# A change to a kernel

A Trainium2 kernel in raw Bass. Each change is traced through the code before it is run; then its result is given, and at the end why.

## The inputs

From the reference program:

~~~python
kernel_name = 'mk_gnn_ffn_d2_gnn_r8_6d3f58'
~~~

The reference program's inputs, by name, type and shape:

~~~text
x: float32 [1250, 512]
src: int32 [41250]
dst: int32 [41250]
edge_attr_512: float32 [41250, 512]
L0_gnn_Wm: float32 [512, 512]
L0_gnn_bm: float32 [512]
L0_gnn_Wu: float32 [512, 1024]
L0_gnn_bu: float32 [512]
L0_gnn_gamma: float32 [512]
L0_gnn_beta: float32 [512]
L0_ffn_router_w: float32 [8, 512]
L0_ffn_w1_all: float32 [8, 256, 512]
L0_ffn_b1_all: float32 [8, 256]
L0_ffn_w2_all: float32 [8, 512, 256]
L0_ffn_b2_all: float32 [8, 512]
L1_gnn_eps: float32 []
L1_gnn_W1: float32 [512, 1024]
L1_gnn_b1: float32 [1024]
L1_gnn_g1: float32 [1024]
L1_gnn_be1: float32 [1024]
L1_gnn_W2: float32 [1024, 512]
L1_gnn_b2: float32 [512]
L1_gnn_g2: float32 [512]
L1_gnn_be2: float32 [512]
L1_ffn_gfc1_w: float32 [512, 512]
L1_ffn_gfc1_b: float32 [512]
L1_ffn_gfc2_w: float32 [8, 512]
L1_ffn_gfc2_b: float32 [8]
L1_ffn_W1: float32 [256, 512]
L1_ffn_b1: float32 [256]
L1_ffn_W2: float32 [512, 256]
L1_ffn_b2: float32 [512]
L1_ffn_ln_g: float32 [512]
L1_ffn_ln_b: float32 [512]
L1_ffn_tv_W1: float32 [8, 256, 512]
L1_ffn_tv_b1: float32 [8, 256]
L1_ffn_tv_W2: float32 [8, 512, 256]
L1_ffn_tv_b2: float32 [8, 512]
L1_ffn_tv_ln_g: float32 [8, 512]
L1_ffn_tv_ln_b: float32 [8, 512]
~~~

## The kernel

This version passes the check below. Parts that the changes do not touch are left out, as marked.

~~~python
from contextlib import ExitStack
import concourse.bass as bass
from concourse import mybir
F32 = mybir.dt.float32
F32R = mybir.dt.float32r
F16 = mybir.dt.float16
BF16 = mybir.dt.bfloat16
I32 = mybir.dt.int32
U32 = mybir.dt.uint32
ALU = mybir.AluOpType
ACT = mybir.ActivationFunctionType
AX = mybir.AxisListType.X
P = 128
NODES, D, EDGES = 1250, 512, 41250
TILES, TP = 10, 125
KT = D // P
GROUP = 4
X_LOADS = 3
SLOTS = 3
WIN = 20
BATCHES = -(-EDGES // (GROUP * P))
TABLE = BATCHES + 7
ROWS_IN = BATCHES + SLOTS
NPAD = 1280
SRC_PAD = 1250
QSTEP = 2000
STEPS = 64
VISITS_MAX = (BATCHES * STEPS + 2) // SLOTS
HOT = 32
SIDE = 26
MAIN = 112
TO_INT = 12582912.0
EXPERTS, FF = 8, 256
HID = 1024
EPS = 1e-5
MERGE = 0.03
COLS = [(0, 417), (417, 417), (834, 416)]
NC3 = len(COLS)
ADDED_LAST = 2
SPANS = [(0, 500), (500, 500), (1000, 250)]
F32R_SAFE = 2048
PASSES = ([[(f, q) for q in range(3) for f in (0, 1)], [(f, q) for q in range(3) for f in (2, 3)]],
          [[(f, q) for q in range(3) for f in (0, 1)] + [(2, 0), (2, 1)], [(2, 2), (3, 0), (3, 1), (3, 2)]])
PARTS_OF = ([(0, 256), (256, 256)], [(0, 384), (256, 256)])
PART_SLOTS, LEAD = (8, 5), (5, 3)
CONVERT = ("dve", "act", "dve", "pool", "pool", "pool", "pool", "pool", "pool", "pool")
BANKS = 8
CHUNK = 384
SUB = CHUNK // P
PARTS = -(-NODES // CHUNK)
COLUMNS = EXPERTS * PARTS * SUB
SPARE_COLUMNS = COLUMNS + PARTS * SUB
PICKS = 2 * TILES
PICK_ROWS = P * (1 + PICKS)
CHUNKS_MAX = EXPERTS + (2 * NODES - EXPERTS) // CHUNK
W1_COLS = KT * FF + 2
GROUPS = [(range(0, 3), 5, 6), (range(3, 6), 8, 9), (range(6, 9), 11, 12), (range(9, 10), 12, 12)]
LAG, RING = 2, 3
JOINT_AT, ROW_AT, OWN_AT, OWN = 6, 6 + KT * KT, 6 + KT * KT + KT, KT + 1
VEC = {}
# ... lines 61 to 65 left out
NVEC = _at
# ... lines 67 to 78 left out
    last = len(GROUPS) - 1
# ... lines 80 to 88 left out
def h3_jobs():
    jobs = []
    hidden = [("gate_hidden", o, c) for c in range(NC3) for o in range(KT)]
    for t in range(TILES):
        jobs.append(("h3_T", t))
        if t + BANKS < TILES:
            jobs.append(("gin_T", t + BANKS))
        if hidden and (COLS[hidden[0][2]][0] + COLS[hidden[0][2]][1] - 1) // TP <= t:
            jobs.append(hidden.pop(0))
    return jobs + hidden
def norm_calls():
    calls = [("h0", t) for t in range(TILES)]
    for t in range(TILES):
        calls += [("update", t), ("x1", t)]
    calls += [("x2", t) for t in range(TILES)] + [("up", h) for h in range(8)] + [("down", h) for h in range(KT)]
    calls += [("x3", t) for t in range(TILES)] + [("y", t) for t in range(TILES)]
    return {call: n for n, call in enumerate(calls)}
def gnn_ffn_kernel(nc, a, out, counts, picked_rows, expert_rows):
    job_number = psum_jobs()
    norm_number = norm_calls()
    with ExitStack() as ctx:
        def sb(name, shape, dt=F32):
            return ctx.enter_context(nc.sbuf_tensor(name, shape, dt))
        def sem(name):
            return ctx.enter_context(nc.semaphore(name))
        XR = sb("X", [P, TILES * D])
        HR = sb("H", [P, TILES, D])
        H = HR[0:TP, :, :]
        HT = sb("HT", [P, KT, NODES])
        with nc.sbuf_tensor("AT", [P, TILES * NPAD], F32R) as AT:
            pass
        late = sb("late", [P, TILES * NPAD])
        U = sb("U", [P, 8 * NODES])
        W = sb("W", [P, 8192])
        rows = sb("rows", [P, 3, D])
        with nc.sbuf_tensor("hi", [P, GROUP, D], F32R) as hi, nc.sbuf_tensor("lo", [P, GROUP, D], F32R) as lo:
# ... lines 125 to 131 left out
        ATX = late[0:TP, :].rearrange("p (s n) -> p s n", s=TILES)
        def view(region, at, parts, *shape):
            n = 1
            for s in shape:
                n *= s
            v = region[0:parts, at:at + n]
            if len(shape) == 2:
                return v.rearrange("p (a b) -> p a b", a=shape[0])
            return v
        X = view(XR, 0, TP, TILES, D)
        ZT = view(U, 0, P, KT, NPAD)
        UP = KT * NPAD
        def slot_view(region, at, n, s):
            return region[:, at + s * n:at + (s + 1) * n]
# ... lines 146 to 151 left out
        NT = TABLE * GROUP
# ... lines 153 to 171 left out
        def route(at, *shape):
            return view(W, 7396 + at, TP, *shape)
# ... lines 174 to 207 left out
        UT = view(U, 0, P, 8, NODES)
# ... lines 209 to 238 left out
        ffn_hidden = view(U, 0, P, 2, NODES)
        hi_flat, lo_flat = (v[:, :, :].rearrange("p a d -> p (a d)") for v in (hi, lo))
        def part_view(flat, layer, k):
            room, width = PARTS_OF[layer][0][1], PARTS_OF[layer][k // TILES][1]
            at = k % PART_SLOTS[layer] * room
            return flat[0:TP, at:at + width]
        psum = [ctx.enter_context(nc.psum_tensor(f"psum{b}", [P, 512], F32)) for b in range(BANKS)]
# ... lines 246 to 254 left out
        zeros = sb("zeros", [P, D], BF16)
# ... lines 256 to 277 left out
        def Q(t):
            return job_number[t]
# ... lines 280 to 303 left out
        index_ready, listed = sem("index_ready"), sem("listed")
        passed = sem("passed")
        chunks_ready = sem("chunks_ready")
        tok_in = [sem(f"tok_landed{s}") for s in range(2)]
# ... lines 308 to 315 left out
        gathered = [sem(f"gathered{t}") for t in range(TILES)]
# ... lines 317 to 340 left out
            def __init__(self, eng, with_base=False):
                self.eng = eng
                self.batch, self.step, self.steps, self.more = (
                    eng.alloc_register(n) for n in ("batch", "step", "steps", "more"))
                eng.reg_mov(self.batch, 0)
                eng.reg_mov(self.step, 0)
                self.load()
            def at(self):
                return self.eng.snap(self.batch, min_val=0, max_val=ROWS_IN - 1)
            def load(self):
                self.eng.reg_load(self.steps, rng[0:1, bass.ds(self.at(), 1)])
            def advance(self):
                eng = self.eng
                eng.reg_add(self.step, self.step, 1)
                eng.reg_sub(self.more, self.steps, self.step)
                eng.reg_alu(self.more, self.more, 1, ALU.min)
                eng.reg_mul(self.step, self.step, self.more)
                eng.reg_add(self.batch, self.batch, 1)
                eng.reg_sub(self.batch, self.batch, self.more)
                self.load()
        def rounds(eng):
            eng.wait_ge(rng_ready, 1)
            return eng.value_load(rng[0:1, TABLE:TABLE + 1], min_val=BATCHES // SLOTS, max_val=VISITS_MAX)
        def wait_converted(eng, s):
            eng.wait_ge(converted[CONVERT[s]], CONVERT[0:s + 1].count(CONVERT[s]))
        def in_place(s):
            return AT3[:, s, 0:NODES], ATX[:, s, 0:NODES]
        class Chunk:
            def __init__(self, eng, name):
                self.eng = eng
                self.expert, self.part, self.parts, self.more = (
                    eng.alloc_register(f"{name}_{n}") for n in ("expert", "part", "parts", "more"))
                eng.reg_mov(self.expert, 0)
                eng.reg_mov(self.part, 0)
                self.load()
            def load(self):
                at = self.eng.snap(self.expert, min_val=0, max_val=EXPERTS + 8)
                self.eng.reg_load(self.parts, moe_n[0:1, bass.ds(at, 1)])
            def column(self):
                eng = self.eng
                eng.reg_alu(self.more, self.expert, EXPERTS, ALU.min)
                eng.reg_mul(self.more, self.more, PARTS)
                eng.reg_add(self.more, self.more, self.part)
                return eng.snap(eng.snap(self.more, min_val=0, max_val=SPARE_COLUMNS // SUB - 1) * SUB)
            def weights(self):
                eng = self.eng
                eng.reg_alu(self.more, self.expert, EXPERTS - 1, ALU.min)
                return eng.snap(self.more, min_val=0, max_val=EXPERTS - 1)
            def advance(self):
                eng = self.eng
                eng.reg_add(self.part, self.part, 1)
                eng.reg_sub(self.more, self.parts, self.part)
                eng.reg_alu(self.more, self.more, 1, ALU.min)
                eng.reg_mul(self.part, self.part, self.more)
                eng.reg_add(self.expert, self.expert, 1)
                eng.reg_sub(self.expert, self.expert, self.more)
                self.load()
        def chunk_rounds(eng):
            eng.wait_ge(chunks_ready, 1)
            return eng.value_load(moe_n[0:1, EXPERTS + 11:EXPERTS + 12], min_val=EXPERTS // 2 - 1, max_val=CHUNKS_MAX // 2 - 1)
        def full(eng, job, loops=0):
            n = Q(job)
            eng.wait_ge(bank_full[n % BANKS], loops + (n // BANKS + 1))
        def emptied(eng, job):
            n = Q(job)
            eng.wait_ge(bank_free[n % BANKS], n // BANKS + 1)
        def spans_under(c, w, spans):
            return [q for q, (c0, w0) in enumerate(spans) if c0 < c + w and c < c0 + w0]
        def bank(job):
            return psum[Q(job) % BANKS]
        def frees(ins, job):
            ins.then_inc(bank_free[Q(job) % BANKS], 1)
        def tile(ap, t):
            return ap[:, :, t * TP:(t + 1) * TP]
        def slot_reader(layer, k):
            if k >= PART_SLOTS[layer]:
                return layer * 2 * TILES + k - PART_SLOTS[layer] + 1
            return layer * 2 * TILES
        block = ctx.enter_context(nc.Block())
        @block.sync
        def _(sp):
            def load_rows(s, first):
                sp.dma_start(edge_rows[s], a["edge_attr"][bass.ds(first, GROUP * P), :]
                             .rearrange("(p j) d -> p (j d)", j=GROUP)).then_inc(rows_landed[s], 16)
# ... lines 425 to 428 left out
            def load_x(to):
                for t in range(0, TILES, GROUP):
                    sp.dma_start(to[:, t:min(t + GROUP, TILES), :], a["x"][:, t:min(t + GROUP, TILES), :]).then_inc(x_in, 16)
# ... lines 432 to 435 left out
            def one_round(i):
                for s in range(SLOTS):
                    if not (isinstance(i, int) and i == 0):
                        sp.wait_ge(sums_full[s], i)
                    if not (isinstance(i, int) and i == 0 and s == 0):
                        load_rows(s, sp.snap(place.at() * (GROUP * P)))
                    place.advance()
# ... lines 443 to 471 left out
            sp.dma_start(expert_rows[P:PICK_ROWS, :].rearrange("(m p) d -> m p d", p=P)[:, TP:P, :].rearrange("m p (h d) -> m (p h) d", h=2),
                         zeros[0:PICKS, :].bitcast(F32).unsqueeze(1).broadcast_to([PICKS, 2 * (P - TP), D // 2])).then_inc(pads_set, 16)
            def by_pick(rows):
                return rows[P:PICK_ROWS, :].rearrange("(k t p) d -> t p k d", k=2, t=TILES)
            def load_weights(s, e):
                sp.dma_start(moe_w1[s], a["moe_w1"][bass.ds(e, 1), :, :].rearrange("e p n -> p (e n)")).then_inc(moe_in[s], 16)
                sp.dma_start(moe_b2[s], a["moe_b2"][bass.ds(e, 1), :].broadcast_to([P, D])).then_inc(moe_in[s], 16)
                sp.dma_start(moe_w2[s], a["moe_w2"][bass.ds(e, 1), :, :, :].rearrange("e p k f -> p (e k) f")).then_inc(moe_in[s], 16)
# ... lines 480 to 500 left out
            for t in range(TILES):
                sp.dma_start(back[t], by_pick(expert_rows)[t]).then_inc(gathered[t], 16)
            sp.wait_ge(h2_ready, TILES)
            sp.dma_start(w1, a["w1"]).then_inc(landed["w1"], 16)
# ... lines 505 to 524 left out
        def _(pl):
# ... lines 526 to 531 left out
            pl.iota(step_base, pattern=[[WIN, STEPS]], base=0, channel_multiplier=0,
                    allow_small_or_imprecise_dtypes=True).then_inc(consts, 1)
            pl.iota(iota_src, pattern=[[1, TP]], base=0, channel_multiplier=0,
                    allow_small_or_imprecise_dtypes=True).then_inc(consts, 1)
            pl.iota(iota_key, pattern=[[QSTEP, TILES], [1, WIN]], base=0, channel_multiplier=0,
                    allow_small_or_imprecise_dtypes=True).then_inc(consts, 1)
            pl.iota(iota_dst, pattern=[[1, HOT]], base=0, channel_multiplier=0,
                    allow_small_or_imprecise_dtypes=True).then_inc(consts, 1)
            pl.iota(iota8[:, :], pattern=[[1, EXPERTS]], base=0, channel_multiplier=0,
                    allow_small_or_imprecise_dtypes=True).then_inc(consts, 1)
            pl.memset(tri[:, :], 1.0).then_inc(pool, 1)
            pl.memset(ones_b[:, :], 1.0).then_inc(pool, 1)
# ... lines 544 to 547 left out
            pl.iota(pick_row, pattern=[[P, PICKS]], base=P, channel_multiplier=1,
                    allow_small_or_imprecise_dtypes=True).then_inc(consts, 1)
            pl.iota(chunk_steps, pattern=[[CHUNK, 4]], base=0, channel_multiplier=0,
                    allow_small_or_imprecise_dtypes=True).then_inc(consts, 1)
            pl.wait_ge(vec_in, 32)
            pl.tensor_scalar(eps1, eps_in, 1.0, None, ALU.add).then_inc(pool, 1)
            def inv_std(name, i):
                pl.wait_ge(var_ready, norm_number[name, i] + 1)
                if name in ("up", "down"):
                    o, v = ch_rstd, ch_ve
                else:
                    o, v = ln_rs[:, i:i + 1], ln_ve[:, i:i + 1]
                pl.tensor_tensor(o, v, minus_half[0:v.shape[0], :], ALU.pow).then_inc(inv_std_ready, 1)
            def scale_and_shift(name, t):
                inv_std(name, t)
                pl.wait_ge(inv_std_ready, norm_number[name, t] + 1)
                pl.tensor_scalar(ln_nb[:, t:t + 1], ln_mv[:, t, 0:1], ln_rs[:, t:t + 1], -1.0, ALU.mult, ALU.mult).then_inc(shift_ready, 1)
# ... lines 565 to 581 left out
            pl.iota(iota_row, pattern=[[1, P]], base=0, channel_multiplier=0,
                    allow_small_or_imprecise_dtypes=True).then_inc(consts, 1)
            pl.iota(no_row, pattern=[[1, SPARE_COLUMNS]], base=PICK_ROWS, channel_multiplier=0,
                    allow_small_or_imprecise_dtypes=True).then_inc(consts, 1)
            for t in range(TILES):
                inv_std("update", t)
# ... lines 588 to 591 left out
            def take_list(to, table, chunk, count):
                pl.tensor_copy(to, table[:, bass.ds(chunk.column(), SUB)]).then_inc(listed, 1)
                chunk.advance()
                pl.wait_ge(listed, count)
                pl.sem_inc(passed, 1)
            def gather(s, chunk, count):
                take_list(fetch_list[s], row_index, chunk, count)
                for r in range(SUB):
                    pl.indirect_dma_start(tok[s][:, r, :], None, picked_rows[:, :],
                                          bass.IndirectOffsetOnAxis(ap=fetch_list[s][:, r:r + 1], axis=0)).then_inc(tok_in[s], 16)
            rest = chunk_rounds(pl)
            ahead, done = Chunk(pl, "ahead"), Chunk(pl, "done")
            pl.wait_ge(dummy_set, 16)
            pl.wait_ge(h1_stored, 16 * TILES)
            pl.wait_ge(index_ready, 1)
            gather(0, ahead, 1)
            gather(1, ahead, 2)
            pl.wait_ge(index_ready, 2)
            def store(s, i, count):
                for r in range(SUB):
                    n = SUB * s + r
                    pl.wait_ge(moe_copied[n % 2], i * 3 + (n // 2 + 2))
                    if r == 0:
                        take_list(store_list[s], store_index, done, count)
                    else:
                        pl.sem_inc(passed, 1)
                    pl.indirect_dma_start(expert_rows[:, :], bass.IndirectOffsetOnAxis(ap=store_list[s][:, r:r + 1], axis=0),
                                          moe_o[s][:, r, :], None).then_inc(moe_stored[s], 16)
# ... lines 620 to 650 left out
        def _(ac):
# ... lines 652 to 654 left out
            for s in range(TILES):
                nc.scalar.activation(ATX[:, s, :], zeros[0:TP, 0:1].broadcast_to([TP, NPAD]), ACT.Copy).then_inc(zeroed, 1)
            ac.wait_ge(vec_in, 32)
            def normalized(layer, t, src, ready):
                ac.wait_ge(shift_ready, layer * TILES + t + 1)
                nc.scalar.activation(H[:, t, :], src, ACT.Identity, scale=ln_rs[:, t:t + 1],
                                     bias=ln_nb[:, t:t + 1]).then_inc(ready, 1)
            def copy_sums(s, i):
                ac.wait_ge(sums_full[s], i + 1)
                ac.wait_ge(sums_T[s], i + 1)
                nc.scalar.activation(sums[s], psum[s][:, 0:P], ACT.Copy).then_inc(sums_copied[s], 1)
            def split_half(layer, k):
                first, width = PARTS_OF[layer][k // TILES]
                if slot_reader(layer, k) > 0:
                    ac.wait_ge(split_used, slot_reader(layer, k))
                    ac.wait_ge(split_lo, slot_reader(layer, k))
                nc.scalar.activation(part_view(hi_flat, layer, k), H[:, k % TILES, first:first + width], ACT.Copy).then_inc(split_hi, 1)
# ... lines 672 to 732 left out
            def rectify(i):
                for s in range(2):
                    for m in range(2):
                        ac.wait_ge(hid_full[s], i * 2 + (m + 1))
                        nc.scalar.activation(hidden[s][:, m, :], psum[4 + m][:, 0:CHUNK], ACT.Relu,
                                             bias=moe_w1[s][:, KT * FF + m:KT * FF + m + 1]).then_inc(hid_ready[s], 1)
# ... lines 739 to 806 left out
        def _(ve):
# ... lines 808 to 810 left out
            def did(ins):
                steps[0] += 1
                ins.then_inc(dve, 1)
            def settle():
                ve.wait_ge(dve, steps[0])
            def chain(ins):
                did(ins)
                settle()
            def layer_norm_stats(src, t):
                chain(nc.vector.bn_stats(ln_st[:, t, :], src))
                chain(nc.vector.bn_aggr(ln_mv[:, t, :], ln_st[:, t, :]))
                nc.vector.tensor_scalar(ln_ve[:, t:t + 1], ln_mv[:, t, 1:2], EPS, None, ALU.add).then_inc(var_ready, 1)
            def normalize(dst, src, name, t):
                ve.wait_ge(inv_std_ready, norm_number[name, t] + 1)
                return nc.vector.tensor_scalar(dst, src, ln_mv[:, t, 0:1], ln_rs[:, t:t + 1], ALU.subtract, ALU.mult)
# ... lines 826 to 832 left out
            def by_batch(v):
                return v.rearrange("p (b j) -> p b j", j=GROUP)
# ... lines 835 to 885 left out
            def flush(s, i):
                at = ve.snap(window[s], min_val=0, max_val=NODES - 1)
                ve.wait_ge(flushed[s - 1], i + 1 + (s > 0))
                ve.wait_ge(counts_full[s], i + 2)
                into = ATX[:, :, bass.ds(at, WIN)]
                nc.vector.tensor_tensor(into, psum[SLOTS + s][0:TP, 0:TILES * WIN].rearrange("p (q w) -> p q w", q=TILES), into, ALU.add)
                ve.wait_ge(sums_T[s], i + 2)
                into = ZT[:, :, bass.ds(at, WIN)]
                nc.vector.tensor_tensor(into, psum[s][:, P:2 * P].rearrange("p (k w) -> p k w", k=KT)[:, :, 0:WIN], into,
                                        ALU.add).then_inc(flushed[s], 1)
            def one_round(i):
                for s in range(SLOTS):
                    hots((s + 1) % SLOTS, i if s < SLOTS - 1 else i + 1, place)
                    flush(s, i)
# ... lines 900 to 929 left out
            def split_half(layer, k):
                first, width = PARTS_OF[layer][k // TILES]
                if slot_reader(layer, k) > 0:
                    ve.wait_ge(split_used, slot_reader(layer, k))
                ve.wait_ge(split_hi, layer * 2 * TILES + k + 1)
                nc.vector.tensor_tensor(part_view(lo_flat, layer, k), H[:, k % TILES, first:first + width],
                                        part_view(hi_flat, layer, k).bitcast(F32), ALU.subtract).then_inc(split_lo, 1)
# ... lines 937 to 941 left out
            for r in range(2):
                for f, q in PASSES[0][r]:
                    job = ("agg_in", f, q)
                    c, w = SPANS[q]
# ... lines 946 to 956 left out
            def choose(g, ts):
                job = ("router", g)
                full(ve, job)
                logits = bank(job)[0:TP, 0:len(ts) * EXPERTS].rearrange("p (t e) -> p t e", t=len(ts))
                for t in ts:
                    did(nc.vector.max(top_v[:, t, :], logits[:, t - ts[0], :]))
# ... lines 963 to 971 left out
                these = slice(ts[0], ts[-1] + 1)
                e8 = iota8[:, :].unsqueeze(1).broadcast_to([TP, len(ts), EXPERTS])
                chain(nc.vector.tensor_copy(top_f[:, these, :], top_i[:, these, 0:2]))
                for k in range(2):
                    did(nc.vector.tensor_tensor(pick[k][:, these, :], e8, top_f[:, these, k].unsqueeze(2).broadcast_to([TP, len(ts), EXPERTS]),
                                                ALU.is_equal))
                settle()
                nc.vector.tensor_tensor(routed[:, these, :], pick[0][:, these, :], pick[1][:, these, :], ALU.add).then_inc(picked, 1)
            def place(g, ts):
                these = slice(ts[0], ts[-1] + 1)
                job = ("rank", g)
                full(ve, job)
                n = len(ts)
                ranks = bank(job)[0:TP, 0:n * EXPERTS].rearrange("p (t e) -> p t e", t=n)
                if g > 0:
# ... lines 987 to 1004 left out
            def hots_of(g, ts):
                n = len(ts)
                if g == 0:
                    ve.wait_ge(consts, 11)
                for j, (k, t) in enumerate((k, t) for k in range(2) for t in ts):
                    did(nc.vector.tensor_scalar(row_hot[g % 2][j], iota_row, rank_row[:, k, t:t + 1], None, ALU.is_equal))
                    ins = nc.vector.tensor_scalar(column_hot[g % 2][j], iota_row[:, 0:COLUMNS], rank_column[:, k, t:t + 1],
                                                  pick_row[:, k * TILES + t:k * TILES + t + 1], ALU.is_equal, ALU.mult)
                    if j < 2 * n - 1:
                        did(ins)
                    else:
                        ins.then_inc(placed, 1)
            def index(g):
                job = ("index", g)
                full(ve, job)
                settle()
                did(nc.vector.tensor_tensor(column_sum[:, 0:COLUMNS], bank(job)[:, 0:COLUMNS], column_sum[:, 0:COLUMNS], ALU.add))
                ve.wait_ge(dve, steps[0])
                ve.sem_inc(bank_free[Q(job) % BANKS], 1)
# ... lines 1024 to 1026 left out
            for t in range(TILES + LAG):
# ... lines 1028 to 1040 left out
                if 1 <= t <= TILES:
# ... lines 1042 to 1046 left out
                    layer_norm_stats(x, t - 1)
                for g, (ts, routed_at, placed_at) in enumerate(GROUPS):
                    if placed_at + 1 == t:
                        index(g)
                    if placed_at == t:
                        place(g, ts)
# ... lines 1053 to 1055 left out
            def per_node(v):
                return v.unsqueeze(2).broadcast_to([TP, TILES, EXPERTS])
            last = len(GROUPS) - 1
            place(last - 1, GROUPS[last - 1][0])
            choose(last, GROUPS[last][0])
            hots_of(last - 1, GROUPS[last - 1][0])
            place(last, GROUPS[last][0])
            hots_of(last, GROUPS[last][0])
            totals = carry[0:1, :]
            chain(nc.vector.tensor_tensor(chunk_hit, chunk_steps[0:1, :].unsqueeze(1).broadcast_to([1, EXPERTS, 4]),
# ... lines 1066 to 1072 left out
            nc.vector.tensor_scalar(moe_n[:, EXPERTS + 11:EXPERTS + 12], rounds_f, 1.0, None, ALU.subtract).then_inc(chunks_ready, 1)
            index(last - 1)
            index(last)
            settle()
            nc.vector.tensor_copy(row_index, column_sum).then_inc(index_ready, 1)
            chain(nc.vector.scalar_tensor_tensor(out=hole, in0=column_sum, scalar=1.0, in1=no_row, op0=ALU.is_lt, op1=ALU.mult))
            nc.vector.tensor_tensor(store_index, column_sum, hole, ALU.add).then_inc(index_ready, 1)
            did(nc.vector.tensor_copy(rtmp, top_v[:, :, 0]))
            settle()
            nc.vector.tensor_tensor(top_v, top_v, per_node(rtmp), ALU.subtract).then_inc(logits_in, 1)
            rest = chunk_rounds(ve)
            def copy_tokens(s, i):
                for f in range(KT):
                    ve.wait_ge(tok_T[s], i * KT + (f + 1))
                    nc.vector.tensor_copy(tokT[s][:, f, :], psum[f][:, 0:CHUNK]).then_inc(tokT_copied[s], 1)
# ... lines 1088 to 1090 left out
            def copy_out(s, i):
                for r in range(SUB):
                    b = (SUB * s + r) % 2
                    ve.wait_ge(moe_full[b], i * 3 + ((SUB * s + r) // 2 + 1))
                    if r == 0 and not isinstance(i, int):
                        ve.wait_ge(moe_stored[s], i * (16 * SUB))
                    nc.vector.tensor_tensor(moe_o[s][:, r, :], psum[6 + b][:, :], moe_b2[s], ALU.add).then_inc(moe_copied[b], 1)
            def one_round(i):
                for s in range(2):
                    copy_tokens(1 - s, i + s)
                    copy_out(s, i)
# ... lines 1102 to 1118 left out
            for t in range(TILES + 1):
                if t < TILES:
                    ve.wait_ge(gathered[t], 16)
                    for k in range(2):
                        chain(nc.vector.scalar_tensor_tensor(out=X[:, t, :], in0=back[t][0:TP, k, :], scalar=rw[:, k, t:t + 1], in1=X[:, t, :],
# ... lines 1124 to 1165 left out
            def hidden_half(v, m):
                return v.rearrange("p (k f) -> p k f", k=KT)[:, :, m * P:(m + 1) * P]
# ... lines 1168 to 1180 left out
            def residual(t):
                job = ("ffn_out", t)
                full(ve, job)
                ve.wait_ge(bias_done, 2 * t + 2)
                frees(nc.vector.tensor_tensor(H[:, t, :], bank(job)[0:TP, :], H[:, t, :], ALU.add), job)
# ... lines 1186 to 1192 left out
                settle()
                chain(nc.vector.bn_aggr(ln_mv[:, t, :], ln_st[:, t, :]))
                nc.vector.tensor_scalar(ln_ve[:, t:t + 1], ln_mv[:, t, 1:2], EPS, None, ALU.add).then_inc(var_ready, 1)
                nc.vector.scalar_tensor_tensor(out=h, in0=h, scalar=ln_mv[:, t, 0:1], in1=rows[0:TP, 1, :],
                                               op0=ALU.subtract, op1=ALU.mult).then_inc(y_scaled, 1)
            for t in range(TILES - ADDED_LAST, TILES):
                ve.wait_ge(y_ready, t + 1)
                nc.vector.tensor_tensor(X[:, t, :], X[:, t, :], H[:, t, :], ALU.add).then_inc(last_ready, 1)
        @block.tensor
        def _(pe):
            for s in range(SLOTS):
                pe.sem_inc(counts_full[s], 1)
                pe.sem_inc(sums_T[s], 1)
            def take(job, loops=0):
                n = Q(job)
                if n >= BANKS:
                    pe.wait_ge(bank_free[n % BANKS], loops + n // BANKS)
                return psum[n % BANKS]
            def fills(ins, job):
                ins.then_inc(bank_full[Q(job) % BANKS], 1)
            def product(job, out_ap, pairs, loops=0):
                take(job, loops)
                for i, (l, r) in enumerate(pairs):
                    mm = nc.tensor.matmul(out_ap, l, r, start=(i == 0), stop=(i == len(pairs) - 1))
                fills(mm, job)
            pe.wait_ge(consts, 1)
            pe.wait_ge(tables, 1)
            nc.tensor.transpose(psum[0][0:TABLE, 0:P], b_min, ident[:, :])
            nc.tensor.transpose(psum[1][0:TABLE, 0:P], b_max, ident[:, :]).then_inc(table_T, 1)
            pe.wait_ge(tables, 2)
            nc.tensor.matmul(psum[2][:, 0:TABLE], base_wide, ident[0:TABLE, 0:TABLE], start=True, stop=True).then_inc(table_T, 1)
            pe.wait_ge(tables, 3)
            nc.tensor.transpose(psum[3][0:2, 0:TABLE], stat, ident[0:TABLE, 0:TABLE]).then_inc(table_T, 1)
            def beside(v):
                if JOINT_AT <= v < ROW_AT:
                    n, k = divmod(v - JOINT_AT, KT)
                    if v == JOINT_AT:
# ... lines 1230 to 1275 left out
            for i in range(SIDE):
                for s in range(SLOTS):
                    visit(s, i)
                if i == 0:
                    pe.wait_ge(cover_ready, 1)
                    nc.tensor.matmul(psum[7][0:1, 0:BATCHES], ones[0:BATCHES, 0:1], covers, start=True,
                                     stop=True).then_inc(cover_full, 1)
                if 2 <= i <= TILES + 1:
                    t = i - 2
# ... lines 1285 to 1303 left out
            def degrees(left, right):
                b = take(("deg",))
                for s in range(TILES):
                    for q in (1, 2, 0):
                        c, w = SPANS[q]
                        one = left[0:TP, 64 - HOT * q:min(129 - HOT * q, P)]
                        mm = nc.tensor.matmul(b[0:one.shape[-1], 0:w], one, right[:, s, c:c + w],
                                              start=(s == 0 and q == 1), stop=(s == TILES - 1 and q == 0), skip_group_check=True)
                fills(mm, ("deg",))
            def degrees_turned():
                job = ("deg_T",)
                b = take(job)
                emptied(pe, ("deg",))
                for t in range(TILES):
                    q, at = divmod(t, 4)
                    mm = nc.tensor.matmul(b[0:TP, t:t + 1], deg_rows[:, at * TP:(at + 1) * TP],
                                          ident[0:2 * HOT + 1, HOT * q:HOT * q + 1], start=True, stop=True)
                fills(mm, job)
            def counts_product(name, layer, r):
                many = pe.snap(over_reg, min_val=0, max_val=1)
                with pe.If(many == 0):
                    for s in range(TILES):
                        if (layer, r, s) == (0, 1, 2):
                            degrees_turned()
                        n = (layer * 2 + r) * TILES + s
                        if layer == 0 and r == 0:
                            wait_converted(pe, s)
                        for flat, ready in ((hi_flat, split_hi), (lo_flat, split_lo)):
                            pe.wait_ge(ready, n + 1)
                            part = part_view(flat, layer, r * TILES + s)
                            for f, q in sorted(PASSES[layer][r]):
                                c, w = SPANS[q]
                                at = f * P - PARTS_OF[layer][r][0]
                                opens = s == 0 and flat is hi_flat
                                b = take((name, f, q)) if opens else bank((name, f, q))
                                mm = nc.tensor.matmul(b[:, 0:w], part[:, at:at + P],
                                                      AT3[:, s, c:c + w], start=opens, stop=False, skip_group_check=True)
                        mm.then_inc(split_used, 1)
                    if layer == 0 and r == 0:
                        degrees(one_r, AT3)
                with pe.If(many > 0):
                    pe.sem_inc(split_used, TILES)
                    if layer == 0 and r == 0:
                        pe.wait_ge(counts_restored, 16)
                        degrees(one_r[:, :].bitcast(F32), ATX)
                    if layer == 1:
                        pe.wait_ge(h2_ready, TILES)
                    elif r == 1:
                        degrees_turned()
                    for f, q in PASSES[layer][r]:
                        c, w = SPANS[q]
                        b = take((name, f, q))
                        for s in range(TILES):
                            nc.tensor.matmul(b[:, 0:w], H[:, s, f * P:(f + 1) * P],
                                             ATX[:, s, c:c + w], start=(s == 0), stop=False, skip_group_check=True)
            for r in range(2):
                counts_product("agg_in", 0, r)
                for job in (("agg_in", f, q) for f, q in PASSES[0][r]):
                    fills(nc.tensor.matmul(bank(job)[:, 0:1], zeros[:, 0:P], zeros[:, 0:1], start=False, stop=True,
                                           skip_group_check=True), job)
            def transposed(job, t):
                b = take(job)
                for f in range(KT):
                    mm = nc.tensor.transpose(b[:, f * TP:(f + 1) * TP], H[:, t, f * P:(f + 1) * P], ident[0:TP, 0:TP])
                fills(mm, job)
            def route(g, ts):
                job = ("router", g)
                take(job)
                for t in ts:
                    emptied(pe, ("h1_T", t))
                    for k in range(KT):
                        mm = nc.tensor.matmul(bank(job)[0:TP, (t - ts[0]) * EXPERTS:(t - ts[0] + 1) * EXPERTS],
                                              h1T[t][:, k, :], router_w[:, k, :], start=(k == 0), stop=(k == KT - 1))
                fills(mm, job)
            def rank(g, ts):
                n = len(ts)
                pe.wait_ge(picked, g + 1)
                b = take(("rank", g))
                nc.tensor.matmul(b[0:TP, 0:(n + 1) * EXPERTS], zeros[0:TP, 0:TP], zeros[0:TP, 0:(n + 1) * EXPERTS],
                                 start=True, stop=False, skip_group_check=True)
                for j, t in enumerate(ts):
                    nc.tensor.matmul(b[0:TP, j * EXPERTS:(j + 1) * EXPERTS], tri[:, :], routed[:, t, :], start=False, stop=False,
                                     skip_group_check=True)
                    mm = nc.tensor.matmul(b[0:TP, (j + 1) * EXPERTS:(n + 1) * EXPERTS].rearrange("p (t e) -> p t e", e=EXPERTS),
                                          ones_b[:, :], routed[:, t:t + 1, :].broadcast_to([TP, n - j, EXPERTS]),
                                          start=False, stop=(j == n - 1), skip_group_check=True)
                fills(mm, ("rank", g))
            def list_rows(g, ts):
                pe.wait_ge(placed, g + 1)
                b = take(("index", g))
                for j in range(2 * len(ts)):
                    mm = nc.tensor.matmul(b[:, 0:COLUMNS], row_hot[g % 2][j], column_hot[g % 2][j], start=(j == 0),
                                          stop=(j == 2 * len(ts) - 1))
                fills(mm, ("index", g))
            pe.wait_ge(consts, 7)
            for t in range(TILES + LAG):
                if t < TILES:
                    for f in range(KT):
                        emptied(pe, ("agg_in", f, t // 4))
                    job = ("update", t)
                    b = take(job)[0:TP, :]
                    for k in range(KT):
                        mm = nc.tensor.matmul(b.rearrange("p (k c) -> p k c", k=KT), ZT[:, k, t * TP:(t + 1) * TP], joint[k],
                                              start=(k == 0), stop=(k == KT - 1))
                    fills(mm, job)
                for g, (ts, routed_at, placed_at) in enumerate(GROUPS):
                    if routed_at == t:
                        if g == 0:
                            pe.wait_ge(landed["router_w"], 16)
                        route(g, ts)
                for g, (ts, routed_at, placed_at) in enumerate(GROUPS):
                    if placed_at == t:
                        rank(g, ts)
                for g, (ts, routed_at, placed_at) in enumerate(GROUPS):
                    if placed_at + 1 == t:
                        list_rows(g, ts)
                if t >= LAG:
                    pe.wait_ge(h1_ready, t - LAG + 1)
                    transposed(("h1_T", t - LAG), t - LAG)
            last = len(GROUPS) - 1
            rank(last - 1, GROUPS[last - 1][0])
            route(last, GROUPS[last][0])
            rank(last, GROUPS[last][0])
            list_rows(last - 1, GROUPS[last - 1][0])
            list_rows(last, GROUPS[last][0])
            rest = chunk_rounds(pe)
            for g in range(len(GROUPS)):
                emptied(pe, ("rank", g))
                emptied(pe, ("router", g))
                emptied(pe, ("index", g))
            for t in range(TILES):
                emptied(pe, ("h1_T", t))
            def turn(s, i):
                pe.wait_ge(tok_in[s], i * (16 * SUB) + 16 * SUB)
                for f in range(KT):
                    if not (isinstance(i, int) and i == 0 and s == 0):
                        pe.wait_ge(tokT_copied[1 - s], (i + (s - 1)) * KT + (f + 1))
                    for r in range(SUB):
                        mm = nc.tensor.transpose(psum[f][:, r * P:(r + 1) * P], tok[s][:, r, f * P:(f + 1) * P], ident[:, :])
                    mm.then_inc(tok_T[s], 1)
            def hide(s, i):
                pe.wait_ge(moe_in[s], i * 48 + 48)
                pe.wait_ge(tokT_copied[s], i * KT + KT)
                for m in range(2):
                    pe.wait_ge(hid_ready[1 - s], (i + s) * 2 + 1)
                    for k in range(KT):
                        mm = nc.tensor.matmul(psum[4 + m][:, 0:CHUNK], moe_w1[s][:, k * FF + m * P:k * FF + (m + 1) * P],
                                              tokT[s][:, k, :], start=(k == 0), stop=(k == KT - 1))
                    mm.then_inc(hid_full[s], 1)
            def project(s, i):
                pe.wait_ge(hid_ready[s], i * 2 + 3)
                for r in range(SUB):
                    n = SUB * s + r
                    pe.wait_ge(moe_copied[n % 2], i * 3 + (n // 2 + 1))
                    for m in range(2):
                        mm = nc.tensor.matmul(psum[6 + n % 2][:, :], hidden[s][:, m, r * P:(r + 1) * P], moe_w2[s][:, m, :],
                                              start=(m == 0), stop=(m == 1))
                    mm.then_inc(moe_full[n % 2], 1)
            turn(0, 0)
            with pe.Fori(0, rest) as i:
                for s in range(2):
                    hide(s, i)
                    turn(1 - s, i + s)
                    project(s, i)
            hide(0, rest)
            turn(1, rest)
            project(0, rest)
            hide(1, rest)
            project(1, rest)
            pe.wait_ge(moe_drained, 1)
            for r in range(2):
                counts_product("gin", 1, r)
                pe.wait_ge(h2_ready, TILES)
                pe.wait_ge(pool, 7)
                for f, q in PASSES[1][r]:
                    job = ("gin", f, q)
                    c, w = SPANS[q]
                    for i in range(w // TP):
                        t = c // TP + i
                        mm = nc.tensor.matmul(bank(job)[:, i * TP:(i + 1) * TP], H[:, t, f * P:(f + 1) * P],
                                              eyeps, start=False, stop=(i == w // TP - 1), skip_group_check=True)
                    fills(mm, job)
            pe.wait_ge(landed["w1"], 16)
            for h in range(8):
                for q, (c, w) in enumerate(COLS):
                    job = ("up", h, q)
                    if h == 0:
                        for span in spans_under(c, w, SPANS):
                            for f in range(KT):
                                emptied(pe, ("gin", f, span))
                    product(job, bank(job)[:, 0:w],
                            [(w1[:, k, h * P:(h + 1) * P], HT[:, k, c:c + w]) for k in range(KT)])
            pe.wait_ge(landed["w2"], 16)
            early = [("down", o, q) for o in range(2) for q in range(NC3)]
            for ks in (range(7), range(7, 8)):
                pe.wait_ge(up_done, ks[-1] + 1)
                for job in early:
                    _, o, q = job
                    c, w = COLS[q]
                    b = take(job) if ks[0] == 0 else bank(job)
                    for k in ks:
                        mm = nc.tensor.matmul(b[:, 0:w], w2[:, k, o * P:(o + 1) * P], UT[:, k, c:c + w],
                                              start=(k == 0), stop=(k == 7), skip_group_check=True)
                    if ks[-1] == 7:
                        fills(mm, job)
            for o in range(2, KT):
                for q, (c, w) in enumerate(COLS):
                    job = ("down", o, q)
                    product(job, bank(job)[:, 0:w],
                            [(w2[:, k, o * P:(o + 1) * P], UT[:, k, c:c + w]) for k in range(8)])
            def down_T(t, fs):
                for f in fs:
                    mm = nc.tensor.transpose(bank(("gin_T", t))[0:TP, f * P:(f + 1) * P], HT[:, f, t * TP:(t + 1) * TP],
                                             ident[:, :])
                return mm
            pe.wait_ge(down_done, KT - 1)
            for t in range(BANKS):
                take(("gin_T", t))
                down_T(t, range(KT - 1))
            pe.wait_ge(down_done, KT)
            for t in range(BANKS):
                fills(down_T(t, [KT - 1]), ("gin_T", t))
            pe.wait_ge(landed["tv_w1"], 64)
            for job in h3_jobs():
                if job[0] == "h3_T":
                    pe.wait_ge(h3_ready, job[1] + 1)
                    transposed(job, job[1])
                elif job[0] == "gin_T":
                    take(job)
                    fills(down_T(job[1], range(KT)), job)
                else:
                    _, o, q = job
                    c, w = COLS[q]
                    if o == 0:
                        for t in range((c + w - 1) // TP + 1):
                            emptied(pe, ("h3_T", t))
                    product(job, bank(job)[:, 0:w],
                            [(gfc1[:, k, o * P:(o + 1) * P], HT[:, k, c:c + w]) for k in range(KT)])
            pe.wait_ge(landed["ffn_small"], 48)
            pe.wait_ge(ghm_ready, 1)
            job = ("gates",)
            b = take(job)
            for k in range(KT):
                nc.tensor.matmul(b[:, 0:EXPERTS], ghmB[:, k, :], gfc2[:, k, :], start=(k == 0), stop=False)
            nc.tensor.matmul(b[:, 0:EXPERTS], ones[0:1, :], gfc2_b, start=False, stop=True)
            for k in range(KT):
                nc.tensor.matmul(b[0:EXPERTS, EXPERTS:EXPERTS + 1], gfc2[:, k, :], ghm[:, k:k + 1], start=(k == 0), stop=False)
            fills(nc.tensor.matmul(b[0:EXPERTS, EXPERTS:EXPERTS + 1], gfc2_b, ones[0:1, 0:1], start=False, stop=True), job)
            pe.wait_ge(g_ready, 1)
            for r in range(3):
                job = ("rows", r)
                product(job, bank(job)[0:TP, :], [(gB9[:, min(r, 1), :], tv_rows[:, FF + r * D:FF + (r + 1) * D])])
            job = ("b1m",)
            b = take(job)
            for m in range(2):
                mm = nc.tensor.matmul(b[:, m:m + 1], tv_rows[:, m * P:(m + 1) * P], g9[0:EXPERTS + 1, :], start=True, stop=True)
            fills(mm, job)
            fw1 = ffn_w1.rearrange("p (k f) -> p k f", k=KT)
            fw2 = ffn_w2.rearrange("p (k n) -> p k n", k=2)
            for m in range(2):
                pe.wait_ge(w1m_ready, m + 1)
                for q, (c, w) in enumerate(COLS):
                    job = ("ffn_hidden", m, q)
                    product(job, bank(job)[:, 0:w],
                            [(fw1[:, k, m * P:(m + 1) * P], HT[:, k, c:c + w]) for k in range(KT)])
            pe.wait_ge(w2m_ready, 1)
            for t in range(TILES):
                job = ("ffn_out", t)
                for q in spans_under(t * TP, TP, COLS):
                    for m in range(2):
                        emptied(pe, ("ffn_hidden", m, q))
                product(job, bank(job)[0:TP, :],
                        [(ffn_hidden[:, k, t * TP:(t + 1) * TP], fw2[:, k, :]) for k in range(2)])
def kernel(**inputs):
    import numpy as np
    import concourse.bacc as bacc
    from concourse.bass_utils import run_bass_kernel_spmd
    g = {k: np.asarray(v) for k, v in inputs.items()}
    def kxm(w):
        return np.ascontiguousarray(w.reshape(-1, P, w.shape[1]).transpose(1, 0, 2))
    def by_partition(i, fill):
        last = np.broadcast_to(fill, (TABLE * GROUP * P - EDGES,)).astype(np.int32)
        return np.concatenate([i, last]).reshape(TABLE, P, GROUP).transpose(1, 0, 2).reshape(P, -1)
    def cols(v):
        return v.reshape(-1, P).T
    f = {
        "x": np.pad(g["x"].reshape(TILES, TP, D).transpose(1, 0, 2), ((0, P - TP), (0, 0), (0, 0))),
        "edges": np.ascontiguousarray(np.concatenate([by_partition(g["dst"], g["dst"][-1]), by_partition(g["src"], SRC_PAD)], axis=1)),
        "edge_attr": np.concatenate([g["edge_attr_512"], np.zeros((ROWS_IN * GROUP * P - EDGES, D), np.float32)]),
        "w_msg": kxm(g["L0_gnn_Wm"]), "w_upd": kxm(g["L0_gnn_Wu"].T),
        "rows": np.stack([g["L0_gnn_bu"], g["L0_gnn_gamma"], g["L0_gnn_beta"]]),
# ... lines 1595 to 1613 left out
    aps = {n: nc.dram_tensor(f"in_{n}", v.shape, mybir.dt.from_np(v.dtype), kind="ExternalInput").ap()
           for n, v in f.items()}
    out = nc.dram_tensor("out", (NODES, D), F32, kind="ExternalOutput").ap()
    counts = nc.dram_tensor("counts", (TP, TILES * NPAD), F32, kind="Internal").ap()
    picked_rows = nc.dram_tensor("picked_rows", (PICK_ROWS, D), F32, kind="Internal").ap()
    expert_rows = nc.dram_tensor("expert_rows", (PICK_ROWS + SPARE_COLUMNS, D), F32, kind="Internal").ap()
# ... lines 1620 to 1623 left out
~~~

## The check

Each version is built for the chip and then run in the instruction-level simulator with its race detector on. The run must end, and the outputs must be finite and agree with the reference within bounds. A version can fail by a data race, a semaphore race, a deadlock, NaN or inf, wrong values, a read of memory that it has not written, or a refusal by the build. The simulator fills memory that was never written with NaN and refuses most reads of bytes that still belong to an earlier tile.

## Change 1, to the kernel above

~~~diff
--- before.py
+++ after.py
@@ -1208,6 +1208,9 @@
                 if n >= BANKS:
                     pe.wait_ge(bank_free[n % BANKS], loops + n // BANKS)
                 return psum[n % BANKS]
+            def keep_busy(b, n):
+                for _ in range(n):
+                    nc.tensor.matmul(b[:, :], zeros[:, 0:P], zeros[:, :], start=True, stop=True)
             def fills(ins, job):
                 ins.then_inc(bank_full[Q(job) % BANKS], 1)
             def product(job, out_ap, pairs, loops=0):
@@ -1389,8 +1392,9 @@
                                           start=False, stop=(j == n - 1), skip_group_check=True)
                 fills(mm, ("rank", g))
             def list_rows(g, ts):
+                b = take(("index", g))
+                keep_busy(b, {len(GROUPS) - 2: 7, len(GROUPS) - 3: 14}.get(g, 0))
                 pe.wait_ge(placed, g + 1)
-                b = take(("index", g))
                 for j in range(2 * len(ts)):
                     mm = nc.tensor.matmul(b[:, 0:COLUMNS], row_hot[g % 2][j], column_hot[g % 2][j], start=(j == 0),
                                           stop=(j == 2 * len(ts) - 1))
@@ -1423,6 +1427,7 @@
             last = len(GROUPS) - 1
             rank(last - 1, GROUPS[last - 1][0])
             route(last, GROUPS[last][0])
+            keep_busy(take(("rank", last)), 4)
             rank(last, GROUPS[last][0])
             list_rows(last - 1, GROUPS[last - 1][0])
             list_rows(last, GROUPS[last][0])
@@ -1459,6 +1464,10 @@
                         mm = nc.tensor.matmul(psum[6 + n % 2][:, :], hidden[s][:, m, r * P:(r + 1) * P], moe_w2[s][:, m, :],
                                               start=(m == 0), stop=(m == 1))
                     mm.then_inc(moe_full[n % 2], 1)
+            pe.wait_ge(index_ready, 1)
+            keep_busy(psum[0], 24)
+            pe.wait_ge(tok_in[0], 16)
+            keep_busy(psum[0], 7)
             turn(0, 0)
             with pe.Fori(0, rest) as i:
                 for s in range(2):
@@ -1471,6 +1480,8 @@
             hide(1, rest)
             project(1, rest)
             pe.wait_ge(moe_drained, 1)
+            pe.wait_ge(gathered[0], 16)
+            keep_busy(bank(("gin",) + PASSES[1][0][0]), 15)
             for r in range(2):
                 counts_product("gin", 1, r)
                 pe.wait_ge(h2_ready, TILES)
@@ -1524,8 +1535,11 @@
             for t in range(BANKS):
                 fills(down_T(t, [KT - 1]), ("gin_T", t))
             pe.wait_ge(landed["tv_w1"], 64)
+            keep_busy(take(("h3_T", 0)), 11)
             for job in h3_jobs():
                 if job[0] == "h3_T":
+                    if job[1] in (2, 3):
+                        keep_busy(take(job), 3)
                     pe.wait_ge(h3_ready, job[1] + 1)
                     transposed(job, job[1])
                 elif job[0] == "gin_T":
@@ -1560,6 +1574,7 @@
             fills(mm, job)
             fw1 = ffn_w1.rearrange("p (k f) -> p k f", k=KT)
             fw2 = ffn_w2.rearrange("p (k n) -> p k n", k=2)
+            keep_busy(take(("ffn_hidden", 0, 0)), 5)
             for m in range(2):
                 pe.wait_ge(w1m_ready, m + 1)
                 for q, (c, w) in enumerate(COLS):
~~~

### Trace

**Step 1. The hunks.**
- Hunk 1 adds `keep_busy(b, n)`: n matmuls of `zeros[:, 0:P]` by `zeros[:, :]` into `b[:, :]`, `start=True, stop=True`, with no semaphore increment.
- Hunk 2, `list_rows`: `take(("index", g))` moves ahead of `wait_ge(placed, g + 1)`. Filler counts are 14 for g=1, 7 for g=2 and 0 for g=0 and g=3.
- Hunk 3: 4 fillers into the bank of `("rank", last)` before `rank(last, ...)`.
- Hunk 4: before `turn(0, 0)`, wait `index_ready` 1, 24 fillers into `psum[0]`, wait `tok_in[0]` 16, 7 more fillers.
- Hunk 5: after `moe_drained`, wait `gathered[0]` 16, 15 fillers into the bank of `("gin", f, q)` for `PASSES[1][0][0]`, which is `("gin", 0, 0)`.
- Hunk 6: 11 fillers into the bank of `("h3_T", 0)`, and 3 each before tiles 2 and 3.
- Hunk 7: 5 fillers into the bank of `("ffn_hidden", 0, 0)`.

**Step 2. Is the filler matmul legal?** The stationary operand is [128,128] bf16 and the moving operand [128,512] bf16. The output is [128,512] fp32, 2048 bytes per partition, exactly one bank. `zeros = sb("zeros", [P, D], BF16)` with D=512 holds both operands. The initialisation of `zeros` is in omitted lines. Printed uses read `zeros[:, 0:P]` on PE in the agg_in closing matmuls and all 512 columns of 20 partitions in the pad DMA. Nothing printed contradicts a full memset. PE only reads SBUF here, so `zeros` is not disturbed.

**Step 3. Does a filler damage an accumulation?** By the Trainium skill's PSUM page, a matmul with `first_mm` clears the written-bits of its whole bank over the quadrants it writes. The fillers therefore must not fall inside an open group.
- `list_rows` opens with `start=(j == 0)` afterwards, over columns 0:96 (`COLUMNS` = 8·4·3). `index` reads just `0:COLUMNS`.
- `rank` opens with a zeros matmul, `start=True`.
- `turn` uses transposes into psum[0] columns 0:384, and `copy_tokens` reads `0:CHUNK`.
- `gin` opens with `start=opens` (s=0, hi) or, in the other branch, `start=(s == 0)`.
- h3_T transposes write 4·125 columns, and ffn_hidden starts at k=0.

Each filler precedes its group's opening, so no partial sum is lost.

**Step 4. Can the moved `take` deadlock?** Before: wait `placed`, then wait `bank_free`. After: the order is reversed. No PE instruction between the two increments a semaphore, so PE needs both conditions before its next signal in either order. For g=1 and g=2 the fillers only occupy time. The bank wait stands ahead of the fillers, so the previous job in that bank has been freed. Closed by `pe.wait_ge(bank_free[n % BANKS], loops + n // BANKS)`. Which job numbers apply is decided in `psum_jobs`, partly left out.

**Step 5. Rank filler.** `keep_busy(take(("rank", last)), 4)` waits on the bank first. `rank` then waits `picked` ≥ 4 and takes again, and a repeated `wait_ge` at the same level consumes nothing. The last router's group is already filled and owns another job number. Closed by `take`.

**Step 6. psum[0] before the expert loop.** The waits just above are `emptied` for every rank, router, index and h1_T job. Any last update job in bank 0 was read before the h1 tile it feeds, and the h1_T waits come after that. So bank 0 has no reader when the 24 fillers run. `index_ready` is incremented by DVE twice, 1 then 2, in its own order, after `index(last)`. DVE needs nothing from PE between `list_rows(last)` and that point, so a PE wait for 1 neither hangs nor has mixed sources.

**Step 7. `pe.wait_ge(tok_in[0], 16)`: which increment meets it?** The incrementing lines are in `gather(0, ahead, 1)`: `for r in range(SUB): pl.indirect_dma_start(tok[s][:, r, :], ...).then_inc(tok_in[s], 16)`. SUB=3, so three gathers each add 16 to `tok_in[0]`, total 48. There is no wait between r=0, r=1 and r=2; `take_list` waits only once, before the loop. All three can be in flight together.

The skill's DMA page says that a DMA's 16 is made of +1 writes by up to 16 engines that finish independently. It warns that two DMAs in flight on one semaphore can satisfy a wait before the first has fully landed. For instance, 10 increments from r=0, 4 from r=1 and 2 from r=2 make 16. Being on the same Pool queue does not help, because completion across the 16 engines is unordered.

The value 16 therefore has no single set of increments behind it. The existing wait in `turn` is `i * (16 * SUB) + 16 * SUB`, which is 48 at i=0. That is all three together and is unambiguous.

**Step 8. Does it matter that no data is read under this wait?** The seven fillers read `zeros` and write `psum[0]`, so no token bytes are consumed early. `turn(0, 0)` still waits for 48 before touching `tok[0]`. Values are safe. The check, however, runs a race detector that fails a wait which different increments can meet, independently of what follows. Printed neighbours keep to full totals: `moe_in` 48, `h1_stored` 16·TILES, `moe_stored` i·48, `landed["tv_w1"]` 64. `back[t]` gets one semaphore per tile. This wait departs from that discipline.

**Step 9. gin filler.** This uses `bank(...)`, not `take`. Token banks 0–3 were covered by `tokT_copied` waits in `hide`, and banks 4–5 by `hid_ready` waits in `project`. Banks 6–7 fall to `moe_drained`, whose increment is in omitted lines. The old bank jobs were emptied before the expert loop. `gathered[0]` gets a single DMA of 16, so its wait is unambiguous. DVE adds `back[0]` into X under `gathered[0]`, and layer 1's split or `h2_ready` depends on that tile. The PE already depended on this landing before `gin`, so no new cycle is visible.

**Step 10. h3 and ffn fillers.** In each h3 place `take` precedes the fillers, and `transposed` would wait on the same bank next. `landed["tv_w1"]` 64 is unchanged. For ffn_hidden the `w1m_ready` wait follows, and `product` takes the same bank again. The freeing lines of their predecessors are partly omitted; the printed protocol closes both.

**Step 11. Weighing.** The bank writes follow the existing free protocol, and no deadlock or wrong value appears. The one fault is `pe.wait_ge(tok_in[0], 16)` against three unordered +16 gathers, present on every schedule where they overlap, and nothing in the code orders them. The forecast is a semaphore race reported at that wait. What remains uncertain is only whether the detector accepts a partial threshold that guards no data.

Verdict before the run: it fails with a semaphore race (chance of passing: 10 in 100).

### Result

The version failed with a semaphore race.

~~~text
SemaphoreRace: PE (I-14114) waits for semaphore $174 tok_landed0 >= 16, which can be met by Pool (I-2433) (incremented it to 16) and also by Pool (I-2439) (incremented it to 48): on hardware the wait may pass after either.
~~~

## Trying a fix

Step 7 found it: PE (I-14114) is `pe.wait_ge(tok_in[0], 16)` on `tok_landed0`, while Pool I-2433 and I-2439 are two of the `SUB` = 3 gathers, at totals 16 and 48. The wait must count all three, `16 * SUB`, as `turn(0, 0)` does.

~~~diff
--- before.py
+++ after.py
@@ -1467,5 +1467,5 @@
             pe.wait_ge(index_ready, 1)
             keep_busy(psum[0], 24)
-            pe.wait_ge(tok_in[0], 16)
+            pe.wait_ge(tok_in[0], 16 * SUB)
             keep_busy(psum[0], 7)
             turn(0, 0)
~~~

At 48 the wait needs every increment of `gather(0, ahead, 1)`, and a refill of `tok[0]` should come only after `turn(0, 0)`, so no other set can meet it. `turn(0, 0)` needs the same 48, so no new cycle arises. The remaining risk is a second fault hidden by the first, at the `gin` filler, which uses `bank` without `take`, or at a moved `take` whose bank frees rest on left-out lines. That risk is modest. Chance of passing: 88 in 100.

The patched version passed the check.

The run confirms in the simulator that `tok_landed0` races no more; the patched version was not run on a chip. The patch cures the fault: its threshold is the full total. It gives up the overlap of the seven fillers with the second and third gathers: they now stand between the landing of `tok[0]` and `turn(0, 0)`. Dropping the wait and keeping the fillers would also serve. The forecast's remark on refills rests on left-out lines.

## Why change 1 failed

A wait must be met by one definite set of increments: where it counts some of several DMAs' equal increments, one that it does not count is safe only when ordered after the wait, or after the increments that it counts. Here the increments of the second and third gathers are ordered after neither. The message reports this; the Trainium skill's DMA page gives its ground, that gathers in flight together on one semaphore finish in no fixed order. Before the change, the wait in `turn` protected these lines by asking for the full total.

On a chip only the timing would shift (not run): the fillers behind the wait touch no token bytes. Only the checker objects.

The trace in hindsight. The forecast was right, and step 7 decided it. Step 8 correctly found that no token bytes are read under the wait. The result settles the doubt closing step 11: the checker does refuse a partial threshold that guards no data. The patched version keeps every filler place and passed, so the simulator found no second fault behind this one, though no run tested a hunk alone. Steps 2, 4, 6, 9 and 10 leaned partly on left-out lines: the memset of `zeros`, `psum_jobs`, the readers of the update banks, the increment of `moe_drained`, the consumers behind `h2_ready`, and the freeing of earlier banks.

To carry over. When a wait is added on a semaphore that several DMAs in flight share, even only to pace filler work, check that its threshold counts every one of them that nothing orders after the wait or after the DMAs already counted. Here that is all three, so 48 and not one DMA's 16.
